# A change to a kernel

A Trainium2 kernel in Tile for eight cores. Each change is traced through the code before it is run; then its result is given, and at the end why.

## The inputs

From the reference program:

~~~python
kernel_name = 'mk_conv_seq_d2_conv_nchw256_7e3a4a'
~~~

The reference program's inputs, by name, type and shape, before any split over the cores:

~~~text
x: bfloat16 [2, 256, 64, 64]
L0_conv_mask: bfloat16 [2, 1, 32, 32]
L0_conv_Wq: bfloat16 [256, 256]
L0_conv_bq: bfloat16 [256]
L0_conv_Wk: bfloat16 [256, 256]
L0_conv_bk: bfloat16 [256]
L0_conv_Wv: bfloat16 [256, 256]
L0_conv_bv: bfloat16 [256]
L0_conv_Wf: bfloat16 [256, 512]
L0_conv_bf: bfloat16 [256]
L1_conv_qkv_w: bfloat16 [256, 768]
L1_conv_qkv_b: bfloat16 [768]
L1_conv_out_w: bfloat16 [256, 256]
L1_conv_out_b: bfloat16 [256]
L1_conv_ca_w1: bfloat16 [256, 64]
L1_conv_ca_b1: bfloat16 [64]
L1_conv_ca_w2: bfloat16 [64, 256]
L1_conv_ca_b2: bfloat16 [256]
L1_conv_sa_w1: bfloat16 [64, 4, 7, 7]
L1_conv_sa_b1: bfloat16 [64]
L1_conv_bn1_g: bfloat16 [64]
L1_conv_bn1_b: bfloat16 [64]
L1_conv_bn1_m: bfloat16 [64]
L1_conv_bn1_v: bfloat16 [64]
L1_conv_sa_w2: bfloat16 [256, 1, 7, 7]
L1_conv_sa_b2: bfloat16 [256]
L1_conv_bn2_g: bfloat16 [256]
L1_conv_bn2_b: bfloat16 [256]
L1_conv_bn2_m: bfloat16 [256]
L1_conv_bn2_v: bfloat16 [256]
~~~

## The kernel

This version passes the check below.

~~~python
import numpy as np
import concourse.bass as bass
from concourse import mybir
BF = mybir.dt.bfloat16
F32 = mybir.dt.float32
F16 = mybir.dt.float16
U16 = mybir.dt.uint16
ACTF = mybir.ActivationFunctionType
ALU = mybir.AluOpType
AX = mybir.AxisListType
EALL = ("core_a", "core_b", "hbm")
def input_shard_spec():
    spec = {"L1_conv_sa_w1": (EALL, None, None, None), "L1_conv_sa_w2": (EALL, None, None, None)}
    for n in ("sa_b1", "bn1_g", "bn1_b", "bn1_m", "bn1_v", "sa_b2", "bn2_g", "bn2_b", "bn2_m", "bn2_v"):
        spec["L1_conv_" + n] = (EALL,)
    return spec
EXP_A, EXP_H, EXP_K = 5.145103251417542e-06, 249.64432627785365, 0.6810701335507963
def _resize_matrix():
    r = np.zeros((64, 32), np.float32)
    for o in range(64):
        s = (o + 0.5) / 2 - 0.5
        i0 = int(np.floor(s))
        f = s - i0
        for i, w in ((i0, 1 - f), (i0 + 1, f)):
            r[o, min(max(i, 0), 31)] += w
    return r
def kernel(tc, ins, outs):
    nc = tc.nc
    out = outs[0]
    pe, act, dve, pool_e, sp = nc.tensor, nc.scalar, nc.vector, nc.gpsimd, nc.sync
    GROUPS = [list(range(8))]
    import ml_dtypes
    rT = np.ascontiguousarray(_resize_matrix().T)
    ident_d = nc.inline_tensor(np.eye(128, dtype=ml_dtypes.bfloat16), name="ident_c")
    rtb_d = nc.inline_tensor(rT.astype(ml_dtypes.bfloat16), name="rtb_c")
    jm_d = nc.inline_tensor(np.tile(np.repeat(np.eye(4, dtype=np.float32), 16, axis=0), (2, 1)), name="jm_c")
    nid_d = nc.inline_tensor((-np.eye(128)).astype(ml_dtypes.bfloat16), name="nid_c")
    def dap(h, offset, dims):
        return bass.AP(tensor=h, offset=offset, ap=[list(d) for d in dims])
    from contextlib import ExitStack
    with ExitStack() as es:
        cst = es.enter_context(tc.sbuf_pool(name="cst", bufs=1))
        wrk = es.enter_context(tc.sbuf_pool(name="wrk", bufs=1))
        ps = es.enter_context(tc.psum_pool(name="ps", bufs=1))
        drm = es.enter_context(tc.tile_pool(name="drm", bufs=1, space=bass.MemoryType.DRAM))
        def psS(dt=F32, shape=(128, 2, 512)):
            return ps.tile(list(shape), dt, name="S", tag="S", bufs=3)
        pid = nc.sync.partition_id()
        ident = cst.tile([128, 128], BF, name="ident")
        sp.dma_start(out=ident[:], in_=ident_d[:, :])
        wraw = {}
        def load_w(n, cols, eng):
            t = cst.tile([128, 2, cols], BF, name="raw_" + n)
            eng.dma_start(out=t[:], in_=ins["L0_conv_" + n][:, :].rearrange("(t p) c -> p t c", p=128))
            wraw[n] = t
        xo = {}
        def load_xo(b):
            t = cst.tile([128, 2, 512], BF, name=f"xo{b}")
            sp.dma_start(
                out=t[:],
                in_=ins["x"][b, :, bass.ds(pid * 8, 8), :].rearrange("(t p) h w -> p t (h w)", p=128),
            )
            xo[b] = t
        load_w("Wk", 256, act)
        load_xo(0)
        load_w("Wv", 256, act)
        load_w("Wq", 256, act)
        x00 = cst.tile([128, 2, 1024], BF, name="x00")
        sp.dma_start(out=x00[:], in_=ins["x"][0, :, 0:16, :].rearrange("(t p) h w -> p t (h w)", p=128))
        load_xo(1)
        def vec(n, eng=pool_e, cols=2, p=128, pre="L1_conv_"):
            t = cst.tile([p, cols], BF, name="v_" + n)
            eng.dma_start(out=t[:], in_=ins[pre + n][:].rearrange("(t p) -> p t", p=p), allow_slow_non_contiguous=True)
            return t
        bk = vec("bk", pre="L0_conv_")
        bq = vec("bq", pre="L0_conv_")
        L = {}
        def late_loads():
            L["bv"] = vec("bv", pre="L0_conv_")
            L["bfv"] = vec("bf", pre="L0_conv_")
            load_w("Wf", 512, pool_e)
            maskb = cst.tile([32, 2, 32], BF, name="maskb")
            pool_e.dma_start(out=maskb[:], in_=ins["L0_conv_mask"][:, 0, :, :].rearrange("b i j -> i b j"))
            rtb = cst.tile([32, 64], BF, name="rtb")
            pool_e.dma_start(out=rtb[:], in_=rtb_d[:, :])
            nident = cst.tile([128, 128], BF, name="nident")
            pool_e.dma_start(out=nident[:], in_=nid_d[:, :])
            rto = cst.tile([32, 8], BF, name="rto")
            sp.dma_start(out=rto[:], in_=rtb_d[:, bass.ds(pid * 8, 8)], allow_slow_non_contiguous=True)
            def load_kxn(n, cols, kt=2, p=128):
                t = cst.tile([p, kt, cols], BF, name="w_" + n)
                pool_e.dma_start(out=t[:], in_=ins["L1_conv_" + n][:, :].rearrange("(t p) c -> p t c", p=p))
                return t
            L.update(maskb=maskb, rtb=rtb, nident=nident, rto=rto)
            L["ca1"] = load_kxn("ca_w1", 64)
            L["ca2"] = load_kxn("ca_w2", 256, kt=1, p=64)
            L["wqkv"] = load_kxn("qkv_w", 768)
            L["wout"] = load_kxn("out_w", 256)
            L["cab1"] = vec("ca_b1", cols=1, p=64)
            L["cab2"] = vec("ca_b2")
            L["bqkv"] = vec("qkv_b", cols=6)
            L["bout"] = vec("out_b")
        wT = {}
        def tr_w(n, kt):
            p_ = psS(BF, (128, 2, 1024))
            t = cst.tile([128, kt, 256], BF, name="T_" + n)
            pv = p_[:].rearrange("p a b -> p (a b)")
            for kc in range(kt):
                for ot in range(2):
                    k = kc * 2 + ot
                    pe.transpose(pv[:, k * 128:(k + 1) * 128], wraw[n][:, ot, kc * 128:(kc + 1) * 128], ident[:])
            dve.tensor_copy(t[:].rearrange("p a b -> p (a b)"), pv[:, :kt * 256])
            wT[n] = t
        KT, VT, QT = {}, {}, {}
        QSC = float(256.0 / np.log(2.0) / np.sqrt(32.0))
        ESC = float(np.log(2.0) / 256.0)
        KG = {(b, ct): cst.tile([128, 8, 512], BF, name=f"KG{b}{ct}", tag=f"KG{b}{ct}", bufs=1) for b in range(2) for ct in range(2)}
        VG = {(b, ct): cst.tile([128, 8, 512], BF, name=f"VG{b}{ct}", tag=f"VG{b}{ct}", bufs=1) for b in range(2) for ct in range(2)}
        own = {}
        def load_k(ct, head=False):
            p_ = psS()
            t = cst.tile([128, 1024], BF, name=f"K0{ct}")
            for hf in range(2):
                for kc in range(2):
                    pe.matmul(p_[:, hf, :], lhsT=wT["Wk"][:, kc, ct * 128:(ct + 1) * 128],
                              rhs=x00[:, kc, hf * 512:(hf + 1) * 512], start=(kc == 0), stop=(kc == 1))
                if head:
                    act.activation(t[:, hf * 512:(hf + 1) * 512], p_[:, hf, :], ACTF.Identity, bias=bkf[:, ct:ct + 1])
            if not head:
                dve.tensor_scalar(t[:], p_[:].rearrange("p a b -> p (a b)"), bk[:, ct:ct + 1], None, op0=ALU.add)
            KT[ct] = t
        def own_k(b):
            p_ = psS()
            for ct in range(2):
                for kc in range(2):
                    pe.matmul(p_[:, ct, :], lhsT=wT["Wk"][:, kc, ct * 128:(ct + 1) * 128],
                              rhs=xo[b][:, kc, :], start=(kc == 0), stop=(kc == 1))
            for ct in range(2):
                t = cst.tile([128, 512], BF, name=f"ko{ct}", tag=f"ko{ct}", bufs=2)
                dve.tensor_scalar(t[:], p_[:, ct, :], bk[:, ct:ct + 1], None, op0=ALU.add)
                own["K", b, ct] = t
        def own_v(b):
            p_ = psS(F32, (128, 4, 256))
            for tt in range(4):
                for kc in range(2):
                    pe.matmul(p_[:, tt, :], lhsT=xo[b][:, kc, tt * 128:(tt + 1) * 128],
                              rhs=wT["Wv"][:, kc, :], start=(kc == 0), stop=(kc == 1))
            for ct in range(2):
                t = cst.tile([128, 4, 128], BF, name=f"vo{ct}", tag=f"vo{ct}", bufs=2)
                dve.tensor_copy(t[:], p_[:, :, ct * 128:(ct + 1) * 128])
                own["V", b, ct] = t
        def share(b):
            order = [(G, k, ct) for ct in range(2) for G, k in ((KG, "K"), (VG, "V"))]
            with tc.collective(replica_groups=GROUPS, shared_outs=[G[b, ct][:] for G, k, ct in order], sems=4) as cc:
                inc = []
                for i, (G, k, ct) in enumerate(order):
                    src = own[k, b, ct]
                    inc.append(cc.remote_dma_broadcast_einops(
                        G[b, ct][:], src[:] if k == "K" else src[:].rearrange("p a c -> p (a c)"),
                        remote_sem=cc.sems[i], repeat="R p f -> S p R f"))
                for i, (G, k, ct) in enumerate(order):
                    cc.wait_inc(cc.sems[i], inc[i], acquire=[G[b, ct][:]])
        def k_tile(b, ct, kt, h):
            r = slice(32 * h, 32 * h + 32)
            if b == 0 and kt < 8:
                return KT[ct][r, kt * 128:(kt + 1) * 128]
            return KG[b, ct][r, kt // 4, (kt % 4) * 128:(kt % 4 + 1) * 128]
        def v_tile(b, ct, kt, h):
            c = slice(h * 32, h * 32 + 32)
            if b == 0 and kt < 8:
                return VT[ct][:, kt, c]
            return VG[b, ct][:, kt // 4, (kt % 4) * 128 + h * 32:(kt % 4) * 128 + h * 32 + 32]
        def load_q(b):
            p_ = psS()
            for ct in range(2):
                for kc in range(2):
                    pe.matmul(p_[:, ct, :], lhsT=wT["Wq"][:, kc, ct * 128:(ct + 1) * 128],
                              rhs=xo[b][:, kc, :], start=(kc == 0), stop=(kc == 1))
            t = cst.tile([128, 2, 512], BF, name=f"Q{b}")
            for ct in range(2):
                dve.tensor_scalar(t[:, ct, :], p_[:, ct, :], bq[:, ct:ct + 1], QSC, op0=ALU.add, op1=ALU.mult)
            QT[b] = t
        def load_v(ct):
            p_ = psS(F32, (128, 8, 128))
            for tt in range(8):
                for kc in range(2):
                    pe.matmul(p_[:, tt, :], lhsT=x00[:, kc, tt * 128:(tt + 1) * 128],
                              rhs=wT["Wv"][:, kc, ct * 128:(ct + 1) * 128], start=(kc == 0), stop=(kc == 1))
            t = cst.tile([128, 8, 128], BF, name=f"V0{ct}")
            dve.tensor_copy(t[:], p_[:])
            VT[ct] = t
        ones = cst.tile([128, 32], BF, name="ones")
        dve.memset(ones[:], 1.0)
        Ss, Ps, OD, Fz = {}, {}, {}, {}
        def qk(b, ct, kt, warm):
            Ss[b, ct, kt] = [psS() for _ in range(2)]
            if warm:
                pe.matmul(Ss[b, ct, kt][0][:, 0, 0:256], lhsT=ident[:], rhs=xo[0][:, 0, 0:256], start=True, stop=True)
            for h in range(4):
                pe.matmul(Ss[b, ct, kt][h // 2][:, h % 2, :],
                          lhsT=k_tile(b, ct, kt, h),
                          rhs=QT[b][32 * h:32 * h + 32, ct, :], start=True, stop=True)
        clk = {"act": 0.0, "dve": 0.0}
        half_b = []
        ready = {}
        def dve_cost(t):
            clk["dve"] = max(clk["dve"], clk["act"]) + t
        def exp_b(u, y, f, P, part):
            fh = f[:].bitcast(F16)
            if part == 0:
                dve.tensor_tensor(fh, fh, fh, op=ALU.mult)
            elif part == 1:
                dve.tensor_scalar(fh, fh, EXP_K, None, op0=ALU.add)
            else:
                dve.tensor_tensor(P[:].rearrange("p a b -> p (a b)"), fh, P[:].rearrange("p a b -> p (a b)"), op=ALU.mult)
                ready[u] = clk["dve"] + 1.0
        def flush_b():
            if half_b:
                args = half_b.pop()
                for part in range(3):
                    exp_b(*args, part)
        def exp_dve(u, S, P):
            y = wrk.tile([128, 1024], U16, name="ey", tag="ey", bufs=2)
            f = wrk.tile([128, 1024], U16, name="ef", tag="ef", bufs=2)
            steps = [
                lambda: dve.tensor_scalar(y[:], S[:].rearrange("p a b -> p (a b)"), 32512.0, 0.0,
                                          op0=ALU.add, op1=ALU.max),
                lambda: dve.tensor_scalar(f[:], y[:], 0xFF, None, op0=ALU.bitwise_and),
                lambda: dve.tensor_scalar(P[:].bitcast(U16).rearrange("p a b -> p (a b)"), y[:], 1, 0x7F80,
                                          op0=ALU.logical_shift_right, op1=ALU.bitwise_and),
                lambda: dve.tensor_scalar(f[:].bitcast(F16), f[:], EXP_H, float(np.sqrt(EXP_A)),
                                          op0=ALU.add, op1=ALU.mult),
            ]
            dve_cost(3.9)
            for i, g in enumerate(steps):
                g()
            half_b.append((u, y, f, P))
            flush_b()
        def ex(b, ct, kt, on_dve):
            u = (b, ct, kt)
            Ps[u] = []
            ready[u] = clk["act"]
            for c in range(2):
                t = wrk.tile([128, 2, 512], BF, name="P", tag="P", bufs=12)
                Ps[u].append(t)
                if c == 1 and on_dve:
                    ready[u] = None
                    exp_dve(u, Ss[u][c], t)
                else:
                    act.activation(t[:], Ss[u][c][:], ACTF.Exp, scale=ESC)
                    clk["act"] += 0.904
            del Ss[u]
        navs = {}
        def av(b, ct, kt):
            i = navs.get((b, ct), 0)
            navs[b, ct] = i + 1
            if i == 0:
                OD[b, ct] = (ps.tile([128, 512], F32, name="O", tag="O", bufs=1),
                             ps.tile([128, 512], F32, name="D", tag="D", bufs=1))
            O, D = OD[b, ct]
            P = Ps.pop((b, ct, kt))
            for h in range(4):
                pe.matmul(O[32 * h:32 * h + 32, :],
                          lhsT=v_tile(b, ct, kt, h),
                          rhs=P[h // 2][:, h % 2, :], start=(i == 0), stop=(i == 31))
            for h in range(4):
                pe.matmul(D[32 * h:32 * h + 32, :], lhsT=ones[:], rhs=P[h // 2][:, h % 2, :],
                          start=(i == 0), stop=(i == 31))
            if i == 31:
                rec = wrk.tile([128, 512], F32, name="rec", tag="rec", bufs=1)
                f = cst.tile([128, 512], BF, name=f"F{b}{ct}")
                if (b, ct) == (1, 1):
                    dve.reciprocal(rec[:], D[:])
                    dve.tensor_tensor(f[:], O[:], rec[:], op=ALU.mult)
                else:
                    dc = wrk.tile([128, 512], F32, name="dc", tag="dc", bufs=1)
                    oc = wrk.tile([128, 512], F32, name="oc", tag="oc", bufs=1)
                    dve.tensor_copy(dc[:], D[:])
                    dve.tensor_copy(oc[:], O[:])
                    dve.reciprocal(rec[:], dc[:])
                    dve.tensor_tensor(f[:], oc[:], rec[:], op=ALU.mult)
                    dve_cost(5.5)
                Fz[b, ct] = f
        M = {}
        conv = {}
        def setup_bias():
            bff = cst.tile([128, 2], F32, name="bff")
            p_ = psS()
            for ot in range(2):
                for kc in range(2):
                    pe.matmul(p_[:, 0, ot:ot + 1], lhsT=wT["Wf"][:, 2 + kc, ot * 128:(ot + 1) * 128],
                              rhs=L["bv"][:, kc:kc + 1], start=(kc == 0), stop=(kc == 1))
            dve.tensor_tensor(bff[:], p_[:, 0, 0:2], L["bfv"][:], op=ALU.add)
            conv["bff"] = bff
            bo = cst.tile([128, 2], F32, name="bo2")
            p2 = psS()
            for ot in range(2):
                for kc in range(2):
                    pe.matmul(p2[:, 0, ot:ot + 1], lhsT=L["wout"][:, kc, ot * 128:(ot + 1) * 128],
                              rhs=L["bqkv"][:, 4 + kc:5 + kc], start=(kc == 0), stop=(kc == 1))
            dve.tensor_tensor(bo[:], p2[:, 0, 0:2], L["bout"][:], op=ALU.add)
            conv["bo"] = bo
            c2h = cst.tile([128, 2], F32, name="c2h")
            dve.tensor_scalar(c2h[:], L["cab2"][:], 0.5, None, op0=ALU.mult)
            conv["c2h"] = c2h
            c1f = cst.tile([64, 1], F32, name="c1f")
            dve.tensor_copy(c1f[:], L["cab1"][:])
            conv["c1f"] = c1f
            bqks = cst.tile([128, 6], F32, name="bqks")
            dve.tensor_scalar(bqks[:, 0:2], L["bqkv"][:, 0:2], 0.125, None, op0=ALU.mult)
            dve.tensor_copy(bqks[:, 2:6], L["bqkv"][:, 2:6])
            conv["bqks"] = bqks
        def setup_mask(b):
            p_ = psS()
            pe.matmul(p_[0:32, 0, 0:8], lhsT=L["maskb"][:, b, :], rhs=L["rto"][:], start=True, stop=True)
            t1 = wrk.tile([32, 8, 128], BF, name="t1", tag="oc", bufs=1)
            dve.tensor_copy(t1[:], p_[0:32, 0, 0:8].unsqueeze(2).broadcast_to([32, 8, 128]))
            p2 = psS()
            for r in range(8):
                pe.matmul(p2[:, 0, r * 64:(r + 1) * 64], lhsT=t1[:, r, :], rhs=L["rtb"][:], start=True, stop=True)
            m = cst.tile([128, 512], BF, name=f"m{b}")
            dve.tensor_copy(m[:], p2[:, 0, :])
            M[b] = m
        l1d = drm.tile([4, 8, 7, 128], BF, name="l1d")
        l2d = drm.tile([2, 4, 7, 128, 4], BF, name="l2d")
        def bvec(n, p):
            t = cst.tile([128, p], BF, name="b_" + n + str(p))
            pool_e.dma_start(out=t[:], in_=dap(ins["L1_conv_" + n], 0, [[0, 128], [1, p]]))
            return t
        cs = {}
        def inv0(v, p, cols, nm):
            tv = cst.tile([p, cols], F32, name="iv_" + nm)
            dve.tensor_scalar(tv[:], v, 1e-5, None, op0=ALU.add)
            hm = cst.tile([p, cols], F32, name="ih_" + nm)
            pool_e.memset(hm[:], -0.5)
            tp = cst.tile([p, cols], F32, name="ip_" + nm)
            pool_e.tensor_tensor(tp[:], tv[:], hm[:], op=ALU.pow)
            cs["inv", nm] = tp
        def setup_conv_0():
            raw1 = cst.tile([32, 7, 7], BF, name="raw1")
            pool_e.dma_start(out=raw1[:], in_=ins["L1_conv_sa_w1"][:, :, :, :].rearrange("i j y x -> (i j) y x"))
            raw2 = cst.tile([8, 4, 7, 7], BF, name="raw2")
            pool_e.dma_start(out=raw2[:], in_=ins["L1_conv_sa_w2"][:, 0, :, :].rearrange("(i j) y x -> i j y x", j=4))
            for n, d, shp in (("bn1_v", [[1, 8], [0, 4], [1, 1]], [32, 1]), ("bn2_v", [[4, 8], [1, 4]], [8, 4]),
                              ("bn1_g", [[1, 8], [0, 4], [1, 1]], [32, 1]), ("bn2_g", [[4, 8], [1, 4]], [8, 4])):
                t = cst.tile(shp, BF, name="s_" + n)
                pool_e.dma_start(out=t[:], in_=dap(ins["L1_conv_" + n], 0, d), allow_slow_non_contiguous=True)
                cs[n] = t
            cs["v1"] = {n: bvec(n, 8) for n in ("bn1_v", "bn1_g", "bn1_m", "bn1_b", "sa_b1")}
            cs["v2"] = {n: bvec(n, 32) for n in ("bn2_v", "bn2_g", "bn2_m", "bn2_b", "sa_b2")}
            jm = cst.tile([128, 4], F32, name="jm")
            pool_e.dma_start(out=jm[:], in_=jm_d[:, :])
            cs["jm"] = jm
            cs["raw"] = raw1, raw2
            for b in range(2):
                for t in range(2):
                    X = cst.tile([128, 8, 70], BF, name=f"X{b}{t}")
                    pool_e.memset(X[:], 0.0)
                    conv["X", b, t] = X
                Y = cst.tile([128, 4, 70], BF, name=f"Y{b}")
                pool_e.memset(Y[:], 0.0)
                conv["Y", b] = Y
        def setup_conv_1():
            raw1, raw2 = cs["raw"]
            l1 = cst.tile([32, 7, 128], BF, name="l1")
            l2 = cst.tile([8, 7, 128, 4], BF, name="l2", tag="KG00", bufs=1)
            pool_e.memset(l1[:], 0.0)
            pool_e.memset(l2[:], 0.0)
            cs["l"] = raw1, raw2, l1, l2
            inv0(cs["bn1_v"][:], 32, 1, "1")
            inv0(cs["bn2_v"][:], 8, 4, "2")
            inv0(cs["v1"]["bn1_v"][:], 128, 8, "b1")
            for n, v in cs["v2"].items():
                t = wrk.tile([128, 8, 4], F32, name="sel", tag="sel", bufs=2)
                dve.tensor_tensor(t[:], v[:].rearrange("p (i j) -> p i j", j=4),
                                  cs["jm"][:].unsqueeze(1).broadcast_to([128, 8, 4]), op=ALU.mult)
                t2 = cst.tile([128, 8], F32, name="sel_" + n)
                dve.tensor_reduce(t2[:], t[:], axis=AX.X, op=ALU.add)
                cs["v2"][n] = t2
            inv0(cs["v2"]["bn2_v"][:], 128, 8, "b2")
        def setup_conv_2():
            raw1, raw2, l1, l2 = cs["l"]
            sc = {}
            for nm, g in (("1", "bn1_g"), ("2", "bn2_g")):
                sc[nm] = cst.tile(list(cs[g].shape), F32, name="ii_" + nm)
                dve.tensor_tensor(sc[nm][:], cs["inv", nm][:], cs[g][:], op=ALU.mult)
            i2 = sc["2"]
            dve.tensor_scalar(l1[:, :, 60:67], raw1[:].rearrange("p y x -> p x y"), sc["1"][:, 0:1], None, op0=ALU.mult)
            for dy in range(7):
                dve.tensor_tensor(l2[:, :, 66 - dy, :], raw2[:, :, dy, :].rearrange("p j x -> p x j"),
                                  i2[:].unsqueeze(1).broadcast_to([8, 7, 4]), op=ALU.mult)
            for i in range(8):
                sp.dma_start(out=l1d[:, i, :, :], in_=l1[4 * i:4 * i + 4, :, :])
            for i in range(8):
                sp.dma_start(out=l2d[i % 2, i // 2], in_=l2[i:i + 1])
            def bias(k, cols):
                vd = cs[f"v{k}"]
                t = cst.tile([128, cols], F32, name=f"cb{k}")
                iv = cst.tile([128, cols], F32, name=f"ci{k}")
                dve.tensor_tensor(iv[:], cs["inv", f"b{k}"][:], vd[f"bn{k}_g"][:], op=ALU.mult)
                dve.tensor_tensor(t[:], vd[f"sa_b{k}"][:], vd[f"bn{k}_m"][:], op=ALU.subtract)
                dve.tensor_tensor(t[:], t[:], iv[:], op=ALU.mult)
                dve.tensor_tensor(t[:], t[:], vd[f"bn{k}_b"][:], op=ALU.add)
                b1 = cst.tile([128, 4], F32, name=f"cbs{k}")
                for par in range(2):
                    q_ = slice(par * 64, par * 64 + 64)
                    dve.tensor_scalar(b1[q_, :], t[q_, :].rearrange("p (i a) -> p a i", a=2)[:, par, :],
                                      1.0 if k == 1 else 0.5, None, op0=ALU.mult)
                return b1
            conv["b1"] = bias(1, 8)
            conv["b2h"] = bias(2, 8)
        def setup_conv_3():
            l1h, o1 = l1d[:].tensor, l1d[:].offset
            for t in range(2):
                T = cst.tile([128, 8, 7, 64], BF, name=f"T1{t}", tag=f"KG0{t}", bufs=1)
                for a in range(2):
                    sp.dma_start(
                        out=T[a * 64:a * 64 + 64].rearrange("p i x r -> p (i x) r"),
                        in_=dap(l1h, o1 + (t * 2 + a) * 8 * 7 * 128, [[1, 64], [128, 56], [1, 64]]))
                conv["T1", t] = T
            conv["T2"] = [cst.tile([128, 2, 7, 4, 64], BF, name=f"T2{i}", tag=f"VG0{i}", bufs=1) for i in range(2)]
        def setup_conv_4(ip):
            l2h, o2 = l2d[:].tensor, l2d[:].offset
            T = wrk.tile([128, 7, 256], BF, name="T2r", tag="T2r", bufs=1)
            for par in range(2):
                sp.dma_start(out=T[par * 64:par * 64 + 64, :, :],
                             in_=dap(l2h, o2 + (par * 4 + ip) * 3584, [[4, 64], [512, 7], [1, 256]]))
            for q in range(4):
                pool_e.tensor_copy(
                    conv["T2"][ip // 2][:, ip % 2, :, q, :].rearrange("p x (j rb) -> p x j rb", j=4),
                    T[:].rearrange("p x (rb q j) -> p x q j rb", q=4, j=4)[:, :, q, :, :])
        st = {}
        nF = [0]
        def halves(b, dt=F32, n=512):
            if b == 0:
                p_ = psS(dt, (128, 2, n))
                return [p_[:, 0, :], p_[:, 1, :]]
            r = []
            for _ in range(2):
                tag = ("S", "O", "S", "D", "S")[nF[0] % 5]
                nF[0] += 1
                r.append(ps.tile([128, n], dt, name=tag, tag=tag, bufs=3 if tag == "S" else 1)[:])
            return r
        def pair(b, nm, shape, dt=BF):
            return [wrk.tile(shape, dt, name=f"{nm}_{i}", tag=f"{nm}_{i}", bufs=1)[:] for i in range(2)]
        def t_fuse(b):
            p_ = halves(b)
            for ot in range(2):
                pe.matmul(p_[ot], lhsT=L["nident"][:], rhs=xo[b][:, ot, :], start=True, stop=False)
                for kc in range(2):
                    pe.matmul(p_[ot], lhsT=wT["Wf"][:, kc, ot * 128:(ot + 1) * 128], rhs=xo[b][:, kc, :],
                              start=False, stop=False)
            for ot in range(2):
                for kc in range(2):
                    pe.matmul(p_[ot], lhsT=wT["Wf"][:, 2 + kc, ot * 128:(ot + 1) * 128], rhs=Fz[b, kc][:],
                              start=False, stop=(kc == 1))
            d = pair(b, "d", [128, 512])
            y0 = pair(b, "y0", [128, 512])
            for ot in range(2):
                dve.scalar_tensor_tensor(d[ot], p_[ot], conv["bff"][:, ot:ot + 1], M[b][:], op0=ALU.add, op1=ALU.mult)
                dve.tensor_tensor(
                    y0[ot].rearrange("p (w r c) -> p r w c", w=8, r=8),
                    d[ot].rearrange("p (r w c) -> p r w c", r=8, w=8),
                    xo[b][:, ot, :].rearrange("p (r w c) -> p r w c", r=8, w=8), op=ALU.add)
            st["y0", b] = y0
        def t_ca1(b):
            p_ = halves(b)[0]
            for kc in range(2):
                pe.matmul(p_[0:64, :], lhsT=L["ca1"][:, kc, :], rhs=st["y0", b][kc], start=(kc == 0), stop=(kc == 1))
            h = wrk.tile([64, 512], BF, name="h", tag="h", bufs=1)
            if b == 1:
                act.activation(h[:], p_[0:64, :], ACTF.Relu, bias=conv["c1f"][:, 0:1])
            else:
                dve.tensor_scalar(h[:], p_[0:64, :], L["cab1"][:, 0:1], 0.0, op0=ALU.add, op1=ALU.max)
            st["h", b] = h
        def t_ca2(b):
            p_ = halves(b)
            for ot in range(2):
                pe.matmul(p_[ot], lhsT=L["ca2"][:, 0, ot * 128:(ot + 1) * 128], rhs=st["h", b][:], start=True, stop=True)
            a = pair(b, "d", [128, 512])
            x1 = pair(b, "x1", [128, 512])
            for ot in range(2):
                act.activation(a[ot], p_[ot], ACTF.Tanh, bias=conv["c2h"][:, ot:ot + 1], scale=0.5)
                dve.tensor_scalar(a[ot], a[ot], 0.5, 0.5, op0=ALU.mult, op1=ALU.add)
                dve.tensor_tensor(x1[ot], a[ot], st["y0", b][ot], op=ALU.mult)
            st["x1", b] = x1
        def t_qk(b, w):
            p_ = halves(b)
            for hp in range(2):
                for kc in range(2):
                    pe.matmul(p_[hp], lhsT=L["wqkv"][:, kc, (w * 2 + hp) * 128:(w * 2 + hp + 1) * 128],
                              rhs=st["x1", b][kc], start=(kc == 0), stop=(kc == 1))
            t = pair(b, f"qk{w}", [128, 512])
            for hp in range(2):
                c = w * 2 + hp
                sc = 0.125 if w == 0 else 1.0
                if b == 1 and hp == 1:
                    act.activation(t[hp], p_[hp], ACTF.Identity, bias=conv["bqks"][:, c:c + 1], scale=sc)
                else:
                    dve.tensor_scalar(t[hp], p_[hp], L["bqkv"][:, c:c + 1], sc, op0=ALU.add, op1=ALU.mult)
            st["qk", b, w] = t
        def t_v(b):
            p_ = halves(b)
            for wp in range(4):
                for kc in range(2):
                    pe.matmul(p_[wp // 2][:, (wp % 2) * 256:(wp % 2) * 256 + 256],
                              lhsT=st["x1", b][kc][:, wp * 128:(wp + 1) * 128],
                              rhs=L["wqkv"][:, kc, 512:768], start=(kc == 0), stop=(kc == 1))
            t = pair(b, "v1", [128, 512])
            for i in range(2):
                cp = act.copy if b == 1 else dve.tensor_copy
                cp(t[i], p_[i])
            st["v", b] = t
        def t_s(b):
            p_ = halves(b)
            q, k = st["qk", b, 0], st["qk", b, 1]
            for hp in range(2):
                for wp in range(4):
                    for w2 in range(2):
                        for h2 in range(2):
                            tok = slice((wp * 2 + w2) * 64, (wp * 2 + w2 + 1) * 64)
                            c = (hp * 4 + wp) * 64
                            pe.matmul(p_[h2][w2 * 64:w2 * 64 + 64, c:c + 64], lhsT=q[hp][h2 * 64:h2 * 64 + 64, tok],
                                      rhs=k[hp][h2 * 64:h2 * 64 + 64, tok], start=True, stop=True)
            mx = pair(b, "mx", [128, 8], F32)
            sx = pair(b, "sx", [128, 8, 64], F32)
            e = pair(b, "e", [128, 8, 64])
            sm = pair(b, "sm", [128, 8], F32)
            rc = pair(b, "rc", [128, 8], F32)
            pv = [p_[h].rearrange("p (g k) -> p g k", k=64) for h in range(2)]
            def sub(h):
                dve.tensor_reduce(mx[h], pv[h], axis=AX.X, op=ALU.max)
                dve.tensor_tensor(sx[h], pv[h], mx[h].unsqueeze(2).broadcast_to([128, 8, 64]), op=ALU.subtract)
                act.activation(e[h], sx[h], ACTF.Exp)
            def nrm(h):
                dve.tensor_reduce(sm[h], e[h], axis=AX.X, op=ALU.add)
                dve.reciprocal(rc[h], sm[h])
                eng = pool_e if (b == 1 and h == 0) else dve
                eng.tensor_tensor(e[h], e[h], rc[h].unsqueeze(2).broadcast_to([128, 8, 64]), op=ALU.mult)
            sub(0)
            sub(1)
            nrm(0)
            nrm(1)
            st["e", b] = e
        def t_tr(b):
            p_ = halves(b, BF, 1024)
            e = st["e", b]
            for g in range(16):
                for w2 in range(2):
                    s = slice(w2 * 64, w2 * 64 + 64)
                    pe.transpose(p_[w2][s, g * 64:(g + 1) * 64], e[g // 8][s, g % 8, :], ident[s, s])
            t = []
            for w2 in range(2):
                s = slice(w2 * 64, w2 * 64 + 64)
                pt = wrk.tile([128, 1024], BF, name=f"pt{w2}", tag=f"pt{w2}", bufs=1)
                cp = act.copy if (b == 1 and w2 == 1) else dve.tensor_copy
                cp(pt[s, :], p_[w2][s, :])
                t.append(pt)
            st["pt", b] = t
        def t_av(b):
            p_ = halves(b)
            pt, v = st["pt", b], st["v", b]
            for hp in range(2):
                for wp in range(4):
                    for h2 in range(2):
                        for w2 in range(2):
                            g = h2 * 8 + hp * 4 + wp
                            c = (hp * 4 + wp) * 64
                            s = slice(w2 * 64, w2 * 64 + 64)
                            h = hp * 2 + h2
                            vc = (wp % 2) * 256 + h * 64
                            pe.matmul(p_[w2][h2 * 64:h2 * 64 + 64, c:c + 64], lhsT=v[wp // 2][s, vc:vc + 64],
                                      rhs=pt[w2][s, g * 64:(g + 1) * 64], start=True, stop=True)
            t = wrk.tile([128, 8, 2, 64], BF, name="ob", tag="ob", bufs=1)
            for w2 in range(2):
                cp = act.copy if (b == 1 and w2 == 1) else dve.tensor_copy
                cp(t[:, :, w2, :], p_[w2].rearrange("p (g q) -> p g q", q=64))
            st["ob", b] = t
        recv = {b: [drm.tile([8, 2, 8, 512], BF, name=f"recv{b}{ct}") for ct in range(2)] for b in range(2)}
        def t_out(b):
            p_ = halves(b)
            ob = st["ob", b][:].rearrange("p (hp g) w q -> p hp (g w q)", hp=2)
            for ot in range(2):
                pe.matmul(p_[ot], lhsT=ident[:], rhs=st["x1", b][ot], start=True, stop=False)
                for kc in range(2):
                    pe.matmul(p_[ot], lhsT=L["wout"][:, kc, ot * 128:(ot + 1) * 128], rhs=ob[:, kc, :],
                              start=False, stop=(kc == 1))
            for ot in range(2):
                x2 = wrk.tile([128, 512], BF, name=f"x2{ot}", tag=f"x2{ot}", bufs=2)
                o_ = x2[:].rearrange("p (r w c) -> p w r c", r=8, w=8)
                i_ = p_[ot].rearrange("p (w r c) -> p w r c", w=8, r=8)
                if b == 1 and ot == 1:
                    act.activation(o_, i_, ACTF.Identity, bias=conv["bo"][:, ot:ot + 1])
                else:
                    dve.tensor_scalar(o_, i_, conv["bo"][:, ot:ot + 1], None, op0=ALU.add)
                st["x2", b, ot] = x2
        def t_xch(b):
            with tc.collective(replica_groups=GROUPS, shared_outs=[recv[b][0][:], recv[b][1][:]], sems=2) as cc:
                for ct in range(2):
                    inc = cc.remote_dma_broadcast_einops(
                        recv[b][ct][:], st["x2", b, ct][:], remote_sem=cc.sems[ct],
                        rearrange="R (a S i) f -> S i a R f", sizes=dict(a=2, i=8))
                    cc.wait_inc(cc.sems[ct], inc, acquire=[recv[b][ct][:]])
            qs = (sp, act) if b == 1 else (sp, sp)
            for ct in range(2):
                qs[ct].dma_start(
                    out=conv["X", b, ct][:, :, 3:67],
                    in_=recv[b][ct][:].rearrange("i a R (r w) -> (a R r) i w", r=8))
            X2 = wrk.tile([128, 4, 256], BF, name="X2", tag="X2", bufs=1)
            for ct in range(2):
                for par in range(2):
                    p0 = par * 64 + ct * 32
                    qs[ct].dma_start(
                        out=X2[p0:p0 + 32, :, :],
                        in_=recv[b][ct][:].rearrange("(ip par) a R (h e) -> par (a R h) ip e", par=2, e=256)[par])
            st["X2", b] = X2
        def t_conv1(b):
            p_ = psS()
            Y = conv["Y", b]
            def ev(ip):
                src, dst = p_[:, ip % 2, ip * 64:(ip + 1) * 64], Y[:, ip, 3:67]
                if b == 1 and ip % 2:
                    act.activation(dst, src, ACTF.Relu, bias=conv["b1"][:, ip:ip + 1])
                else:
                    dve.tensor_scalar(dst, src, conv["b1"][:, ip:ip + 1], 0.0, op0=ALU.add, op1=ALU.max)
            for ip in range(4):
                for t in range(2):
                    for dx in range(7):
                        for par in range(2):
                            i = ip * 2 + par
                            pe.matmul(p_[par * 64:par * 64 + 64, ip % 2, ip * 64:(ip + 1) * 64],
                                      lhsT=conv["T1", t][:, i, dx, :], rhs=conv["X", b, t][:, i, dx:dx + 64],
                                      start=(t == 0 and dx == 0), stop=(t == 1 and dx == 6))
                if ip:
                    ev(ip - 1)
            ev(3)
        every = {0: [drm.tile([128, 8, 256], BF, name=f"ev0{ip}") for ip in range(4)]}
        def t_conv2(b, ip):
            p_ = psS()
            Y = conv["Y", b]
            for q in range(4):
                for dx in range(7):
                    for par in range(2):
                        s = slice(par * 64, par * 64 + 64)
                        pe.matmul(p_[s, 0, q * 64:(q + 1) * 64], lhsT=conv["T2"][ip // 2][s, ip % 2, dx, q, :],
                                  rhs=Y[s, ip, dx:dx + 64], start=(dx == 0), stop=(dx == 6))
            z = wrk.tile([128, 256], BF, name=f"z{ip}", tag=f"z{ip}", bufs=1)
            act.activation(z[:], p_[:, 0, 0:256], ACTF.Tanh, bias=conv["b2h"][:, ip:ip + 1], scale=0.5)
            dve.tensor_scalar(z[:], z[:], 0.5, 0.5, op0=ALU.mult, op1=ALU.add)
            dve.tensor_tensor(z[:], z[:], st["X2", b][:, ip, :], op=ALU.mult)
            st["z", b, ip] = z
        def t_gather(b):
            if b == 1:
                every[1] = [cst.tile([128, 8, 256], BF, name=f"ev1{ip}", tag=f"KG1{ip // 2}" if ip % 2 else f"VG1{ip // 2}", bufs=1) for ip in range(4)]
            with tc.collective(replica_groups=GROUPS, shared_outs=[e_[:] for e_ in every[b]], sems=4) as cc:
                def fin(ip):
                    cc.wait_inc(cc.sems[ip], inc[ip], acquire=[every[b][ip][:]])
                    for par in range(2):
                        sp.dma_start(
                            out=out[b, :, :, :].rearrange("(R i j) (h y) w -> i (j h) R (y w)", i=8, j=4, y=4)[2 * ip + par],
                            in_=every[b][ip][par * 64:par * 64 + 64, :, :])
                inc = {}
                for ip in range(4):
                    if b == 1:
                        t_conv2(b, ip)
                    inc[ip] = cc.remote_dma_broadcast_einops(
                        every[b][ip][:], st["z", b, ip][:], remote_sem=cc.sems[ip], repeat="R p f -> S p R f")
                    if ip:
                        fin(ip - 1)
                fin(3)
        tail = [t_fuse, t_ca1, t_ca2, lambda b: t_qk(b, 0), lambda b: t_qk(b, 1), t_v, t_s, t_tr, t_av, t_out, t_xch,
                t_conv1] + [(lambda b, ip=ip: t_conv2(b, ip) if b == 0 else None) for ip in range(4)] + [t_gather]
        EN = mybir.EngineType
        with tc.manual_schedule(engines={EN.PE, EN.Activation, EN.DVE}):
            bkf = cst.tile([128, 2], F32, name="bkf")
            tr_w("Wk", 2)
            tr_w("Wv", 2)
            dve.tensor_copy(bkf[:], bk[:])
            own_k(0)
            tr_w("Wq", 2)
            own_v(0)
            share(0)
            load_k(0, head=True)
            load_q(0)
            late_loads()
            jobs = {}
            def put(n0, step, fs, cost, slot=True):
                for i, f in enumerate(fs):
                    n = n0 + i * step
                    while n in jobs:
                        n += 1
                    jobs[n] = f, cost, slot
            put(0, 1, [lambda: load_v(0)], 1.2)
            put(9, 3, [lambda: own_k(1), lambda: own_v(1)], 1.25)
            put(13, 1, [lambda: share(1)], 0.0, False)
            put(16, 3, [lambda: load_k(1), lambda: load_v(1), lambda: load_q(1)], 1.3)
            put(8, 1, [setup_conv_0], 0.0, False)
            put(37, 1, [setup_conv_1], 2.0, False)
            put(33, 1, [lambda: tr_w("Wf", 4)], 0.6)
            put(44, 1, [setup_conv_2], 2.5, False)
            put(67, 1, [setup_conv_3], 0.0, False)
            put(71, 3, [lambda ip=ip: setup_conv_4(ip) for ip in range(4)], 0.0, False)
            put(52, 4, [setup_bias, lambda: setup_mask(0), lambda: setup_mask(1)], 1.0)
            tcost = [2.1, 0.7, 1.2, 1.4, 1.4, 1.2, 5.5, 1.3, 1.3, 1.4, 0.0, 0.9, 0.5, 0.5, 0.5, 0.5, 0.0]
            units = [(b, ct, kt) for b in range(2) for ct in range(2) for kt in range(32)]
            LAG, DEPTH = 2, 5
            pend = []
            def flush(n, force):
                while pend:
                    m, u = next(((m, u) for m, u in pend if ready[u] is not None and ready[u] <= clk["act"]
                                 and m <= n - LAG), (None, None))
                    late = pend[0][0] <= n - DEPTH
                    if u is None or late:
                        m, u = pend[0]
                        if not (force or late):
                            return
                        if ready[u] is None:
                            flush_b()
                    pend.remove((m, u))
                    av(*u)
                    if not force:
                        return
            was = False
            for n, u in enumerate(units):
                tk = (n - 69) // 3 if n >= 69 and (n - 69) % 3 == 0 else len(tail)
                busy = tk < len(tail) or (n in jobs and jobs[n][2])
                on_dve = n >= 4 and u[2] < 29 and clk["dve"] - clk["act"] < 1.5 and not busy
                qk(*u, not was)
                was = on_dve
                if half_b and not on_dve and clk["dve"] <= clk["act"]:
                    flush_b()
                ex(*u, on_dve)
                pend.append((n, u))
                flush(n, u[2] == 31)
                if n in jobs:
                    f, c, _ = jobs.pop(n)
                    dve_cost(c)
                    f()
                if tk < len(tail):
                    dve_cost(tcost[tk])
                    tail[tk](0)
            assert not jobs and not pend and (127 - 69) // 3 + 1 >= len(tail)
            for f in tail:
                f(1)
~~~

## The check

Each version is built for the chip and then run in the instruction-level simulator with its race detector on. The run must end, and the outputs must be finite and agree with the reference within bounds. A version can fail by a data race, a semaphore race, a deadlock, NaN or inf, wrong values, a read of memory that it has not written, or a refusal by the build. The simulator fills memory that was never written with NaN and refuses most reads of bytes that still belong to an earlier tile. Tile gives a tile its slot at its first write; tiles of one tag take their slots in the order in which the code first writes them, while other ready work may be reordered; a deadlock over slots is found when the kernel is built. The race detector takes semaphore waits and drains, with what follows from them, as order. Queue order serves between TensorE's matmuls and transposes, except in the row-tile case below; on another engine it does not order a compute instruction's write after an earlier compute instruction's read, whatever the distance. It also counts as data races, when nothing orders them, two engines on one PSUM bank and 32-partition quadrant, reads included; two matmuls from different row tiles of one tiling mode into one bank and quadrant; and two Pool instructions in which different Q7 cores both read or both write the same 16 partitions, the cores being counted from each operand's start partition. A wait on an engine's compute instruction covers its earlier compute instructions. Most reads of SBUF or PSUM bytes last written under another tensor's name are refused, padding included.

## Change 1, to the kernel above

~~~diff
--- before.py
+++ after.py
@@ -4,6 +4,7 @@
 BF = mybir.dt.bfloat16
 F32 = mybir.dt.float32
 F16 = mybir.dt.float16
+I32 = mybir.dt.int32
 U16 = mybir.dt.uint16
 ACTF = mybir.ActivationFunctionType
 ALU = mybir.AluOpType
@@ -15,6 +16,7 @@
         spec["L1_conv_" + n] = (EALL,)
     return spec
 EXP_A, EXP_H, EXP_K = 5.145103251417542e-06, 249.64432627785365, 0.6810701335507963
+D_MIN, D_MAX = 1e-18, 1e18
 def _resize_matrix():
     r = np.zeros((64, 32), np.float32)
     for o in range(64):
@@ -34,6 +36,7 @@
     ident_d = nc.inline_tensor(np.eye(128, dtype=ml_dtypes.bfloat16), name="ident_c")
     rtb_d = nc.inline_tensor(rT.astype(ml_dtypes.bfloat16), name="rtb_c")
     jm_d = nc.inline_tensor(np.tile(np.repeat(np.eye(4, dtype=np.float32), 16, axis=0), (2, 1)), name="jm_c")
+    hm_d = nc.inline_tensor(np.repeat(np.eye(4, dtype=np.float32), 32, axis=0), name="hm_c")
     nid_d = nc.inline_tensor((-np.eye(128)).astype(ml_dtypes.bfloat16), name="nid_c")
     def dap(h, offset, dims):
         return bass.AP(tensor=h, offset=offset, ap=[list(d) for d in dims])
@@ -251,6 +254,73 @@
                     clk["act"] += 0.904
             del Ss[u]
         navs = {}
+        bads = {}
+        lim = cst.tile([128, 2], F32, name="lim")
+        pool_e.memset(lim[:, 0:1], -D_MAX)
+        pool_e.memset(lim[:, 1:2], D_MIN)
+        def softmax_guard(b):
+            c_ = ps.tile([1, 1], F32, name="S", tag="S", bufs=3) if b == 0 else ps.tile([1, 1], F32, name="O", tag="O", bufs=1)
+            for ct in range(2):
+                for i in range(2):
+                    pe.matmul(c_[:], lhsT=ones[:, 0:1], rhs=bads[b, ct][:, i:i + 1], start=(ct + i == 0), stop=(ct + i == 2))
+            ci = cst.tile([1, 1], I32, name=f"flag{b}")
+            (dve.tensor_copy if b == 0 else act.copy)(ci[:], c_[:])
+            rv = nc.values_load(ci[0:1, 0:1], min_val=0, max_val=4096)
+            with tc.If(rv > 0):
+                redo(b)
+        def redo(b):
+            hm = wrk.tile([128, 4], F32, name="hm", tag="hm", bufs=1)
+            sp.dma_start(out=hm[:], in_=hm_d[:, :])
+            o1 = wrk.tile([128, 128], BF, name="o1", tag="T2r", bufs=1)
+            dve.memset(o1[:], 1.0)
+            zz = wrk.tile([128, 512], BF, name="zz", tag="junk", bufs=1)
+            dve.memset(zz[:], 0.0)
+            for ct in range(2):
+                kf = KG[b, ct][:].rearrange("p r k -> p (r k)")
+                vf = VG[b, ct][:].rearrange("p r k -> p (r k)")
+                acc = wrk.tile([128, 512], F32, name="racc", tag="dc", bufs=1)
+                dve.memset(acc[:], 0.0)
+                with tc.For_i(0, 4, 1) as h:
+                    qm = wrk.tile([128, 512], BF, name="rqm", tag="ge", bufs=1)
+                    dve.tensor_tensor(qm[:], QT[b][:, ct, :], hm[:, bass.ds(h, 1)].broadcast_to([128, 512]), op=ALU.mult)
+                    neg = wrk.tile([1, 2, 512], BF, name="rneg", tag="ey", bufs=2)
+                    for qt in range(4):
+                        m = wrk.tile([128, 1], F32, name="rm", tag="rm", bufs=1)
+                        dve.memset(m[:], -3.0e38)
+                        with tc.For_i(0, 8, 1) as kc:
+                            sq = psS(F32, (128, 512))
+                            pe.matmul(sq[:], lhsT=qm[:, qt * 128:(qt + 1) * 128], rhs=kf[:, bass.ds(kc * 512, 512)],
+                                      start=True, stop=True)
+                            mt = wrk.tile([128, 1], F32, name="rmt", tag="rmt", bufs=1)
+                            dve.tensor_reduce(mt[:], sq[:], axis=AX.X, op=ALU.max)
+                            dve.tensor_tensor(m[:], m[:], mt[:], op=ALU.max)
+                        mh = wrk.tile([128, 2], BF, name="rmh", tag="rmh", bufs=1)
+                        dve.tensor_copy(mh[:, 0:1], m[:])
+                        dve.tensor_tensor(mh[:, 1:2], m[:], mh[:, 0:1], op=ALU.subtract)
+                        for i in range(2):
+                            r_ = psS(F32, (1, 128))
+                            pe.matmul(r_[:], lhsT=mh[:, i:i + 1], rhs=ident[:], start=True, stop=True)
+                            dve.tensor_scalar(neg[:, i, qt * 128:(qt + 1) * 128], r_[:], -1.0, None, op0=ALU.mult)
+                    od = psS()
+                    for i in range(2):
+                        pe.matmul(od[:, i, :], lhsT=o1[:], rhs=zz[:], start=True, stop=False)
+                    with tc.For_i(0, 32, 1) as kt:
+                        sT = psS(F32, (128, 512))
+                        pe.matmul(sT[:], lhsT=kf[:, bass.ds(kt * 128, 128)], rhs=qm[:], start=True, stop=False)
+                        for i in range(2):
+                            pe.matmul(sT[:], lhsT=o1[0:1, :], rhs=neg[0:1, i, :], start=False, stop=(i == 1))
+                        pp = wrk.tile([128, 512], BF, name="rp", tag="ef", bufs=2)
+                        act.activation(pp[:], sT[:], ACTF.Exp, scale=ESC)
+                        pe.matmul(od[:, 0, :], lhsT=vf[:, bass.ds(kt * 128, 128)], rhs=pp[:], start=False, stop=False)
+                        pe.matmul(od[:, 1, :], lhsT=o1[:], rhs=pp[:], start=False, stop=False)
+                    for i in range(2):
+                        pe.matmul(od[:, i, :], lhsT=o1[:], rhs=zz[:], start=False, stop=True)
+                    rr = wrk.tile([128, 512], F32, name="rr", tag="rec", bufs=1)
+                    dve.reciprocal(rr[:], od[:, 1, :])
+                    dve.tensor_tensor(rr[:], od[:, 0, :], rr[:], op=ALU.mult)
+                    dve.tensor_tensor(rr[:], rr[:], hm[:, bass.ds(h, 1)].broadcast_to([128, 512]), op=ALU.mult)
+                    dve.tensor_tensor(acc[:], acc[:], rr[:], op=ALU.add)
+                dve.tensor_copy(Fz[b, ct][:], acc[:])
         def av(b, ct, kt):
             i = navs.get((b, ct), 0)
             navs[b, ct] = i + 1
@@ -269,7 +339,11 @@
             if i == 31:
                 rec = wrk.tile([128, 512], F32, name="rec", tag="rec", bufs=1)
                 f = cst.tile([128, 512], BF, name=f"F{b}{ct}")
+                bad = cst.tile([128, 2], F32, name=f"bad{b}{ct}")
                 if (b, ct) == (1, 1):
+                    junk = wrk.tile([128, 512], BF, name="junk", tag="junk", bufs=1)
+                    act.activation(junk[:], D[:], ACTF.Relu, bias=lim[:, 0:1], accum_out=bad[:, 0:1])
+                    act.activation(junk[:], D[:], ACTF.Relu, bias=lim[:, 1:2], scale=-1.0, accum_out=bad[:, 1:2])
                     dve.reciprocal(rec[:], D[:])
                     dve.tensor_tensor(f[:], O[:], rec[:], op=ALU.mult)
                 else:
@@ -279,7 +353,14 @@
                     dve.tensor_copy(oc[:], O[:])
                     dve.reciprocal(rec[:], dc[:])
                     dve.tensor_tensor(f[:], oc[:], rec[:], op=ALU.mult)
-                    dve_cost(5.5)
+                    dve_cost(6.7)
+                    dve.tensor_reduce(bad[:, 0:1], dc[:], axis=AX.X, op=ALU.max)
+                    dve.tensor_reduce(bad[:, 1:2], dc[:], axis=AX.X, op=ALU.min)
+                    pool_e.tensor_scalar(bad[:, 0:1], bad[:, 0:1], D_MAX, None, op0=ALU.is_gt)
+                    pool_e.tensor_scalar(bad[:, 1:2], bad[:, 1:2], D_MIN, None, op0=ALU.is_lt)
+                b01 = cst.tile([128, 2], BF, name=f"b01{b}{ct}")
+                pool_e.tensor_scalar(b01[:], bad[:], 0.0, None, op0=ALU.is_gt)
+                bads[b, ct] = b01
                 Fz[b, ct] = f
         M = {}
         conv = {}
@@ -736,9 +817,12 @@
                     f, c, _ = jobs.pop(n)
                     dve_cost(c)
                     f()
+                if n == 67:
+                    softmax_guard(0)
                 if tk < len(tail):
                     dve_cost(tcost[tk])
                     tail[tk](0)
             assert not jobs and not pend and (127 - 69) // 3 + 1 >= len(tail)
+            softmax_guard(1)
             for f in tail:
                 f(1)
~~~

### Trace

1. The diff, hunk by hunk.
 - `I32`, `D_MIN`, `D_MAX`: names only.
 - `hm_d`: an inline [128, 4] fp32 head mask.
 - `lim`, `softmax_guard`, `redo`: small `cst` tiles, PSUM tags S and O, and `wrk` tags `hm`, `T2r`, `junk`, `dc`, `ge`, `ey`, `rm`, `rmt`, `rmh`, `ef`, `rec`. `redo` reads `KG[b, ct]`, `VG[b, ct]`, `QT[b]` and rewrites `Fz[b, ct]`.
 - `av`: new tiles `bad` and `b01`, two ACT passes over D for (1,1), and DVE and Pool flag work otherwise.
 - Cost 5.5 becomes 6.7.
 - Main loop: `softmax_guard(0)` at n = 67 after the job of that n, and `softmax_guard(1)` before the second tail.

2. Are all four `bads` present when the guards run? Batch 0 covers units n = 0 to 63, since 2 × 32 = 64. At n = 63, `u[2]` is 31, so `flush(n, True)` runs until `pend` is empty and (0,1) reaches i = 31. At n = 127 the same happens for (1,1). `bads[0, 0]` and `bads[0, 1]` exist at n = 67. Closed by the forced flush.

3. Flag arithmetic. For (0,0), `bad[:, 0:1]` receives the maximum of `dc`, then Pool turns it into 0 or 1; the minimum is treated likewise. Both columns are written before `b01` reads them. For (1,1), `accum_out` sums relu(D − 1e18) and relu(1e-18 − D); ordinary D gives 0 for both. `lim` is written by two Pool memsets under its own name. All Pool operands (`bad`, `b01`, `lim`) are in SBUF, and Pool works in place on the same partitions. Nothing fails here.

4. Does the count matmul use PSUM legally? `c_` is [1, 1] fp32; lhsT is `ones[:, 0:1]` and rhs is [128, 1] bf16. (ct, i) gives ct+i = 0, 1, 1, 2: start on the first, stop on the last, four additions into one group. The copy out is by DVE or ACT, which may read PSUM, into an SBUF int32 tile. Tag S has three two-bank slots, six banks, with O and D one each: eight in all, as before. Batch 0 takes S because O and D at n = 67 belong to (1,0); batch 1 takes O after the (1,1) reads. No bank is added.

5. Slots inside `redo`. `od` holds one S slot while `sT` takes another, so three suffice. `racc` in tag `dc` comes after the (0,1) `dc` and before that of (1,0). `o1` in tag `T2r` is written at n = 67, before the T2r tile of `setup_conv_4` at n = 71. `ey` and `ef` are free because `exp_dve` ends with `flush_b()` at once. These tags are first written in an order consistent with their last uses.

6. Next, the large operands of `redo(0)`: `kf = KG[b, ct][:].rearrange(...)` and `vf = VG[b, ct][:]...`. In the code before the change, batch 0's last read of `KG[0, 0]` is `k_tile(0, 0, 31, h)` in `qk` at n = 31, and of `KG[0, 1]` at n = 63. The guard moves the last read of both to n = 67. Who else owns these tags?
 - `KG00`, bufs=1: `l2 = cst.tile([8, 7, 128, 4], BF, name="l2", tag="KG00", bufs=1)` in `setup_conv_1`, put at n = 37.
 - `KG00`, `KG01`: `T1{t}` with `tag=f"KG0{t}"` in `setup_conv_3`, put at n = 67.
 - `VG00`, `VG01`: the `T2` tiles, first written by `setup_conv_4` from n = 71.

7. Are the job numbers exact? The jobs put at 33, 44, 52, 56 and 60 leave 37 and 67 free, so `setup_conv_1` runs at 37 and `setup_conv_3` at 67. In the loop body the `if n in jobs:` block precedes `if n == 67: softmax_guard(0)`. So `setup_conv_3` is also traced before the guard. VG00 and VG01 are safe, with first write at 71 behind the reads at 67.

8. Follow tag KG00 by hand. One slot, 8 × 512 × 2 = 8192 bytes per partition.
 - Tile 1: `KG[0, 0]`, filled by `share(0)`.
 - n = 37: `pool_e.memset(l2[:], 0.0)` is the first write of tile 2 and needs the slot, which is free only after every access of tile 1.
 - Those accesses now include the `redo(0)` matmuls `rhs=kf[:, bass.ds(kc * 512, 512)]` and `lhsT=kf[:, bass.ds(kt * 128, 128)]` at n = 67.
 - The third tile, `T10`, is first written at n = 67, still before the guard.

9. Can the scheduler move the guard's reads ahead of the `l2` memset? PE, ACT and DVE are in `manual_schedule`, so they keep the written order. At n = 44, `setup_conv_2` has DVE write `l2[:, :, 66 - dy, :]`, which depends on the Pool memset of `l2`. The DVE work of `redo(0)`, including the `qm` multiply its matmuls read, stands behind that in DVE order. The cycle is: `l2` memset waits for the release of `KG[0, 0]`; that release waits for `redo(0)`'s matmuls; they need `qm` from DVE; DVE stands at the n = 44 write of `l2`; that write waits for the memset. Being Pool work, the memset may float, but no position satisfies the cycle.

10. Could the `tc.If` rescue this, since the flag is normally 0? Slots and order are settled while building, and the accesses in the block are recorded whether or not it is taken. The branch also stands behind n = 44 on DVE, because `ci` is copied there. The dependence stays.

11. KG01 has the same shape: `T11` is filled by `sp.dma_start` at n = 67 before the guard reads `KG[0, 1]`. SP is not manually ordered, so that alone might be placed later; KG00 cannot be. For batch 1, `ev1{ip}` takes KG1x and VG1x in `t_gather(1)`, after `softmax_guard(1)`, so no such conflict arises.

12. Weighing. The flags, PSUM use and `wrk` tags hold up. The certain fault is the extended life of `KG[0, 0]` past the first write of `l2` in a one-slot tag, closed into a cycle by DVE's fixed order. It arises on every schedule and before any simulation, so stale bytes are never reached. A refusal of the dynamic loops or the branch is only a lesser possibility. The forecast is a slot deadlock found at build.

Verdict before the run: it deadlocks (chance of passing: 5 in 100).

### Result

The version deadlocked.

~~~text
concourse.bass_interp.DeadlockException: Deadlock detected!
Tile l2_1176 (needed by I-1178, InstMemset from kernel.py::449) is waiting for a slot of tag 'KG00' of pool 'cst' (bufs=1); all of that tag's slots are held by KG00_125.
Tile S_1491 (needed by I-1493, InstMatmult from kernel.py::201) is waiting for a slot of tag 'S' (without tag= or offset=, a tile's tag is its name) of pool 'ps' (bufs=3); all of that tag's slots are held by S_1447, S_1473, S_1474.
Tile T11_1960 (needed by I-1961, InstDMACopy from kernel.py::498) is waiting for a slot of tag 'KG01' of pool 'cst' (bufs=1); all of that tag's slots are held by KG01_126.
If the tiles on a line above must be live at the same time, raise bufs= for their tag or give some of them another tag.
Core 0, ins I-1367, InstTensorTensor from kernel.py::471 deadlocked waiting for instruction I-1178, InstMemset from kernel.py::449 to complete in instruction I-1367
Core 0, ins I-1368, InstTensorTensor from kernel.py::471 deadlocked waiting for instruction I-1178, InstMemset from kernel.py::449 to complete in instruction I-1368
Core 0, ins I-1368, InstTensorTensor from kernel.py::471 deadlocked waiting for instruction I-1367, InstTensorTensor from kernel.py::471 to start in instruction I-1368
Core 0, ins I-1369, InstTensorTensor from kernel.py::471 deadlocked waiting for instruction I-1368, InstTensorTensor from kernel.py::471 to start in instruction I-1369
Core 0, ins I-1372, InstTensorTensor from kernel.py::
~~~

## Trying a fix

Steps 8 and 9 found it: I-1178 (line 449) is the `l2` memset awaiting `KG00_125`, and I-1367 (471) DVE's stalled `l2` multiply. `T11_1960` is step 11's KG01 clash; `S_1491` likely follows DVE's stall. All KG0x reuse must follow the guard; the message is cut.

~~~diff
--- before.py
+++ after.py
@@ -777,9 +777,9 @@
             put(16, 3, [lambda: load_k(1), lambda: load_v(1), lambda: load_q(1)], 1.3)
             put(8, 1, [setup_conv_0], 0.0, False)
-            put(37, 1, [setup_conv_1], 2.0, False)
+            put(68, 1, [setup_conv_1], 2.0, False)
             put(33, 1, [lambda: tr_w("Wf", 4)], 0.6)
-            put(44, 1, [setup_conv_2], 2.5, False)
-            put(67, 1, [setup_conv_3], 0.0, False)
-            put(71, 3, [lambda ip=ip: setup_conv_4(ip) for ip in range(4)], 0.0, False)
+            put(74, 1, [setup_conv_2], 2.5, False)
+            put(82, 1, [setup_conv_3], 0.0, False)
+            put(85, 3, [lambda ip=ip: setup_conv_4(ip) for ip in range(4)], 0.0, False)
             put(52, 4, [setup_bias, lambda: setup_mask(0), lambda: setup_mask(1)], 1.0)
             tcost = [2.1, 0.7, 1.2, 1.4, 1.4, 1.2, 5.5, 1.3, 1.3, 1.4, 0.0, 0.9, 0.5, 0.5, 0.5, 0.5, 0.0]
~~~

With the jobs at 68, 74, 82 and 85 to 94, `l2`, both `T1` tiles and both `T2` tiles are first written after the guard at 67. `t_conv1(0)` runs at 102 and `t_conv2(0)` from 105, so their operands still precede them. No space is added, where another tag for `l2` would cost 7168 bytes per partition. The branch and its nested loops, hidden until now, remain the main risk. Chance of passing: 66 in 100.

The patched version passed the check.

The pass confirms that slots for `l2`, `T1` and `T2` can be ordered behind the guard, which cures the fault and keeps the whole change. Given up is the chance to prepare the filters before 68. "All KG0x reuse must follow the guard" is unproven for `T11`, as moving `setup_conv_3` was not tested alone. The pass does not show that `redo` gives right numbers, since ordinary sums leave its flag 0; the patched version was not run on a chip.

## Why change 1 failed

The deciding rule is that the next tile of a one-slot tag gets the slot only after every access of the tile that holds it, joined to the fixed DVE order that `manual_schedule` gives. Without the change the last use of `KG[0, 0]` was in `qk` at n = 31, ahead of `setup_conv_1` at 37, which protected these lines. The build stops while the instructions are being ordered, so no program exists and nothing reaches a chip.

The trace in hindsight. Steps 6 to 9 decided it: the later reads of `KG[0, 0]` against `l2`'s first write, closed by DVE order.

Step 11 left `T11` open. The message shows it waiting, but not whether that wait alone would close a circle, since its DMA is on SP. Step 5 found three S slots sufficient; the patched version leaves `redo` and the tag's `bufs=3` unchanged and passes, which supports reading the S wait as a consequence of the stopped DVE. Step 10 is borne out: the accesses inside `tc.If` count when slots are ordered.

To carry over. When a change adds a later read of a tile, list every tile of its tag in written order, and find the one that needs this tile's slot. Check that nothing the new read waits for, through data or through an engine's fixed order, depends on the first write of that tile. Writing that tile after the new read in the code, and after the whole `If` or loop that holds the read, is one way.
